# A change to a kernel

A Trainium2 kernel in raw Bass. Each change is traced through the code before it is run; then its result is given, and at the end why.

## The inputs

The reference program's inputs, by name, type and shape:

~~~text
x: float32 [8, 128, 512]
ctx_4096: float32 [8, 128, 512]
mask_Bx1x4096_ff1: float32 [8, 1, 512]
L0_xattn_Wq: float32 [64, 128]
L0_xattn_bq: float32 [64]
L0_xattn_Wk: float32 [64, 128]
L0_xattn_bk: float32 [64]
L0_xattn_Wv: float32 [64, 128]
L0_xattn_bv: float32 [64]
L0_xattn_Wo: float32 [128, 64]
L0_xattn_bo: float32 [128]
L0_ffn_gate_w: float32 [16, 512]
L0_ffn_bias: float32 [16]
L0_ffn_Wg: float32 [16, 256, 512]
L0_ffn_Wu: float32 [16, 256, 512]
L0_ffn_Wd: float32 [16, 512, 256]
L0_ffn_Sg: float32 [256, 512]
L0_ffn_Su: float32 [256, 512]
L0_ffn_Sd: float32 [512, 256]
L1_xattn_Wq: float32 [512, 512]
L1_xattn_bq: float32 [512]
L1_xattn_Wk: float32 [512, 512]
L1_xattn_bk: float32 [512]
L1_ffn_W: float32 [512, 512]
L1_ffn_bias: float32 [512]
L1_ffn_calib_min: float32 [512]
L1_ffn_calib_max: float32 [512]
L2_xattn_Wq: float32 [512, 512]
L2_xattn_Wk: float32 [512, 128]
L2_xattn_Wv: float32 [512, 128]
L2_xattn_Wo: float32 [512, 512]
L2_ffn_A: float32 [8, 16, 512]
L2_ffn_B: float32 [8, 512, 16]
L2_ffn_Wr: float32 [8, 512]
L2_ffn_br: float32 [8]
L3_ffn_gate_w: float32 [512, 8]
L3_ffn_up_w: float32 [512, 1024]
L3_ffn_down_w: float32 [1024, 512]
L3_ffn_fc1_w: float32 [512, 256]
L3_ffn_fc2_w: float32 [256, 512]
L3_ffn_expert_w: float32 [256, 256]
L3_ffn_ln_gamma: float32 [512]
L3_ffn_ln_beta: float32 [512]
~~~

## The kernel

This version passes the check below. Parts that the changes do not touch are left out, as marked.

~~~python
import concourse.bass as bass
from concourse import mybir
from contextlib import ExitStack
F32 = mybir.dt.float32
F32R = mybir.dt.float32r
BF16 = mybir.dt.bfloat16
ALU = mybir.AluOpType
ACT = mybir.ActivationFunctionType
AX = mybir.AxisListType
P = 128
B = 8
D = 512
# ... lines 13 to 20 left out
class Core:
    def __init__(self, nc, ctx, dram):
        self.nc, self.ctx, self.dram, self.sems = nc, ctx, dram, []
        self.x = ctx.enter_context(nc.sbuf_tensor("x_res", [P, B, D], F32))
        self.ident = ctx.enter_context(nc.sbuf_tensor("ident", [P, P], F32))
# ... lines 26 to 55 left out
def sbuf(nc, scope, name, shape, dt=F32):
    return scope.enter_context(nc.sbuf_tensor(name, shape, dt))
class Norm:
    def __init__(self, core, scope, name, stat=None, mv=None, rs=None):
        self.core = core
# ... lines 61 to 72 left out
    def scale(self, pool, b):
# ... lines 74 to 83 left out
class Ahead(Norm):
# ... lines 85 to 88 left out
    def pool(self, pool):
        for b in range(B):
            self.scale(pool, b)
# ... lines 92 to 95 left out
def load_inputs_in(core, lay):
# ... lines 97 to 100 left out
    with nc.Block() as block:
# ... lines 102 to 112 left out
        def _(pool):
            pool.memset(core.ident[:, :], 0.0).then_inc(const_ready, 1)
# ... lines 115 to 117 left out
            pool.affine_select(out=core.ident[:, :], in_=core.ident[:, :],
# ... lines 119 to 129 left out
class NormTurned:
    def __init__(self, core, scope, name, hi, lo, bank=0, rows=2):
        self.core, self.hi, self.lo, self.first_bank, self.rows = core, hi, lo, bank, rows
# ... lines 133 to 145 left out
    def pe(self, pe, batches=range(B)):
        for b in batches:
# ... lines 148 to 150 left out
            for c in range(NC):
                mm = pe.transpose(self.core.psum[:, self.first_bank + b % 2, c * P:(c + 1) * P],
                                  self.xn[:, b % self.rows, c * P:(c + 1) * P], self.core.ident[:, :])
# ... lines 154 to 171 left out
        self.core, self.name, self.pieces, self.raw = core, name, pieces, core.raw
# ... lines 173 to 213 left out
A0_WIN, A0_HEADS, A0_DH = 128, 8, 8
A0_DK = A0_HEADS * A0_DH
A0_SLOT, A0_GROUPS = 32, 2
A0_PER_GROUP = A0_HEADS // A0_GROUPS
A0_WINS = D // A0_WIN
A0_MAX_ROW, A0_MASK_ROW = 24, 25
# ... lines 220 to 223 left out
A0_FIRST = (0, A0_GROUPS * P, 2 * A0_GROUPS * P, 2 * A0_GROUPS * P + A0_DK,
            2 * A0_GROUPS * P + 2 * A0_DK, 2 * A0_GROUPS * P + 2 * A0_DK + A0_COLS)
def l0_attention(core):
    nc, dram, ps = core.nc, core.dram, core.psum
    scale = float(A0_DH) ** -0.5
    with ExitStack() as lay:
        on_all = sbuf(nc, lay, "a0_on_all", [P, B, A0_WINS, A0_DK])
# ... lines 231 to 239 left out
        with ExitStack() as part:
# ... lines 241 to 243 left out
            xn = sbuf(nc, part, "a0_xn", [P, 2, D])
            q_lo = sbuf(nc, part, "a0_q_sel", [P, D], F32R)
            q = sbuf(nc, part, "a0_q", [P, 2, D], F32R)
            kf = sbuf(nc, part, "a0_kf", [P, 2, D])
# ... lines 248 to 254 stand in the diff
            ahead = Ahead(core, part, "a0")
            zeroed = core.sem("a0_zeroed")
            xn_ready = core.sem("a0_xn_ready")
            mask_ready = core.sem("a0_mask_ready")
# ... lines 259 to 262 left out
            q_ready = core.sem("a0_q_ready")
            kf_ready = core.sem("a0_kf_ready")
            k_sel_ready = core.sem("a0_k_sel_ready")
            k_ready = core.sem("a0_k_ready")
            v_ready = core.sem("a0_v_ready")
            scores_done = core.sem("a0_scores_done")
            max_ready = core.sem("a0_max_ready")
            max_turned = core.sem("a0_max_turned")
            q_max_ready = core.sem("a0_q_max_ready")
            keyed_done = core.sem("a0_keyed_done")
            exp_ready = core.sem("a0_exp_ready")
            pv_done = core.sem("a0_pv_done")
            o_ready = core.sem("a0_o_ready")
            o_turned = core.sem("a0_o_turned")
            rec_ready = core.sem("a0_rec_ready")
            on_ready = core.sem("a0_on_ready")
# ... lines 279 to 283 left out
            Q_BANK, K_BANK, V_BANK, M_BANK, S_BANK = 0, 1, 2, 3, 4
            GELU_BANK, OUT_BANK = 4, 6
            UNITS = B * A0_GROUPS
            STEPS = 2 * UNITS
            PAIR = 2 * A0_SLOT
# ... lines 289 to 291 left out
                return late_mask[:, b - HB, :]
            def key_mask(eng, b, ready, before):
                eng.tensor_scalar(mask_of(b), mask_of(b), 0.0, cols[:, C_MASKC:C_MASKC + 1], ALU.is_gt,
                                  ALU.mult).then_inc(ready, 1)
# ... lines 296 to 307 stand in the diff
                    for h in range(HALVES):
                        part_b = slice(h * B // HALVES, (h + 1) * B // HALVES)
                        sp.dma_start(ctx[:, part_b, :], dram["ctx"][part_b].rearrange("b p s -> p b s"))\
                          .then_inc(ctx_loaded[h], 16)
# ... lines 312 to 317 left out
                    sp.wait_ge(proj_done, UNITS)
                    sp.wait_ge(v_ready, B)
                    sp.wait_ge(kf_ready, UNITS)
                    core.prefetch(sp, "a0")
                @block.gpsimd
                def _(pool):
# ... lines 324 to 330 stand in the diff
                    pool.wait_ge(cols_ready, 1)
                    for b in range(B):
                        if b >= HB:
                            pool.wait_ge(mask_loaded, 16)
                        if b >= 1:
                            key_mask(pool, b, mask_ready, 2 * b - 2)
                        for g in range(A0_GROUPS):
                            u = A0_GROUPS * b + g
                            pool.wait_ge(k_sel_ready, u + 1)
                            if u >= 2:
                                pool.wait_ge(keyed_done, 2 * u - 2)
                            pool.tensor_tensor(k[:, u % 2, :], kf[:, u % 2, :],
                                               k_hi[:, u % 2, :].bitcast(F32),
                                               ALU.subtract).then_inc(k_ready, 1)
                    ahead.pool(pool)
# ... lines 346 to 352 stand in the diff
                            act.wait_ge(q_ready, u)
# ... lines 354 to 383 stand in the diff
                            act.wait_ge(out_done, b - 1)
                        act.activation(gl[:, b % 2, :], ps[0:A0_DK, GELU_BANK + b % 2, :], ACT.Gelu)\
                           .then_inc(gelu_ready, 1)
                @block.vector
                def _(dve):
                    def normalise(b):
                        if b >= 2:
                            dve.wait_ge(proj_done, A0_GROUPS * (b - 1))
                        dve.tensor_scalar(xn[:, b % 2, :], core.x[:, b, :], core.mean(b),
                                          core.rstd(b), ALU.subtract, ALU.mult).then_inc(xn_ready, 1)
                    def stack(u):
                        b, g = divmod(u, A0_GROUPS)
# ... lines 396 to 402 left out
                        dve.scalar_tensor_tensor(out=kf[:, u % 2, :], in0=ps[:, K_BANK, :],
                                                 scalar=cols[:, C_BK + g:C_BK + g + 1],
                                                 in1=mask_of(b), op0=ALU.add,
                                                 op1=ALU.mult).then_inc(kf_ready, 1)
                        dve.wait_ge(q_sel_ready, u + 1)
                        if u >= 2:
                            dve.wait_ge(keyed_done, 2 * u - 2)
                        dve.scalar_tensor_tensor(out=q[:, u % 2, :], in0=ps[:, Q_BANK, :],
                                                 scalar=cols[:, C_BQ + g:C_BQ + g + 1],
                                                 in1=q_lo[:, :].bitcast(F32), op0=ALU.add,
                                                 op1=ALU.subtract).then_inc(q_ready, 1)
                    def values_biased(b):
                        dve.wait_ge(v_done, b + 1)
                        dve.wait_ge(zeroed, 3)
                        if b >= 2:
                            dve.wait_ge(pv_done, A0_GROUPS * (b - 1))
                        dve.tensor_tensor(
                            v[:, b % 2, :, :, 0:A0_DH],
                            ps[:, K_BANK, 0:A0_WINS * A0_DK].rearrange(
                                "p (w h d) -> p w h d", w=A0_WINS, h=A0_HEADS),
                            bv.rearrange("p (h d) -> p h d", h=A0_HEADS).unsqueeze(1)
                            .broadcast_to([P, A0_WINS, A0_HEADS, A0_DH]),
                            ALU.add).then_inc(v_ready, 1)
                    def divide(u):
                        b, g = divmod(u, A0_GROUPS)
                        dve.wait_ge(o_turned, u + 1)
                        dve.reciprocal(rec[:, :, :], turned_o()[:, :, :, A0_DH]).then_inc(rec_ready, 1)
                        dve.wait_ge(rec_ready, u + 1)
                        dve.tensor_tensor(
                            on_all[:, b, :, :].rearrange("p w (h d) -> p w h d", h=A0_HEADS)
                            [:, :, A0_PER_GROUP * g:A0_PER_GROUP * (g + 1), :],
                            turned_o()[:, :, :, 0:A0_DH],
                            rec[:, :, :].unsqueeze(3).broadcast_to([P, A0_WINS, A0_PER_GROUP, A0_DH]),
                            ALU.mult).then_inc(on_ready, 1)
# ... lines 437 to 475 stand in the diff
                        dve.scalar_tensor_tensor(out=tmp[:, b % 2, :], in0=ps[:, OUT_BANK + b % 2, :],
                                                 scalar=cols[:, C_BO:C_BO + 1], in1=out_mask[:, b, :],
                                                 op0=ALU.add, op1=ALU.mult).then_inc(tmp_ready, 1)
                        dve.wait_ge(tmp_ready, b + 1)
# ... lines 480 to 484 left out
                def _(pe):
                    def project(u):
                        b, g = divmod(u, A0_GROUPS)
                        pe.wait_ge(xn_ready, b + 1)
                        if u >= 1:
# ... lines 490 to 558 stand in the diff
                        pe.wait_ge(on_ready, A0_GROUPS * (b + 1))
                        if b >= 2:
                            pe.wait_ge(gelu_ready, b - 1)
                        for w in range(A0_WINS):
                            mm = pe.transpose(ps[0:A0_DK, GELU_BANK + b % 2, w * A0_WIN:(w + 1) * A0_WIN],
                                              on_all[:, b, w, :], core.ident[:, :])
                        mm.then_inc(on_turned, 1)
                    def project_out(b):
                        pe.wait_ge(gelu_ready, b + 1)
                        if b >= 2:
                            pe.wait_ge(tmp_ready, b - 1)
# ... lines 570 to 595 stand in the diff
                        if b + 1 < B:
                            turn_back(b + 1)
                        project_out(b)
F0_E, F0_TOPK, F0_I = 16, 4, 256
# ... lines 600 to 608 left out
def l0_ffn(core):
    nc, dram, ps = core.nc, core.dram, core.psum
    with ExitStack() as lay:
# ... lines 612 to 624 left out
        slot_no, tile_no, expert_no, tokens_no, lower, row_no, spare = (const[:, i:j] for i, j in zip(at, at[1:]))
        before_f = sbuf(nc, lay, "f0_before_f", [P, 2 * P])
        before = sbuf(nc, lay, "f0_before", [P, 2 * P], BF16)
# ... lines 628 to 716 left out
        def job_place(j):
            half, ic = divmod(j, F0_IC)
            return ic, slice(half * F0_HALF, (half + 1) * F0_HALF)
        with nc.Block() as block:
# ... lines 721 to 870 left out
            def _(dve):
# ... lines 872 to 910 left out
                def put():
# ... lines 912 to 916 left out
                    after(dve.tensor_tensor(earlier[:, :, :], lower.rearrange("p (e f) -> p e f", e=F0_E),
# ... lines 918 to 948 left out
                def send(b):
                    n = slice(b * F0_TOPK, (b + 1) * F0_TOPK)
# ... lines 951 to 1036 left out
            def _(pe):
                def job(j):
# ... lines 1039 to 1041 left out
                    for n in range(2):
                        out = ps[:, 2 * (j % 2) + n, :]
                        w = slice(ic * P, (ic + 1) * P)
# ... lines 1045 to 1048 left out
                def down():
                    pe.wait_ge(dn_lo_ready, 1)
                    for b in range(B):
# ... lines 1052 to 1055 left out
                        rows = slice(b * P, (b + 1) * P)
# ... lines 1057 to 1061 left out
                def logits():
                    pe.wait_ge(gate_lo_ready, 1)
                    pe.wait_ge(turned.lo_ready, B)
                    for h in range(HALVES):
                        rows = slice(h * HT, (h + 1) * HT)
# ... lines 1067 to 1070 left out
                def turn_logits():
                    pe.wait_ge(logit_ready, HALVES)
                    for b in range(B):
                        mm = pe.transpose(ps[:, LOGITS, b * F0_E:(b + 1) * F0_E],
                                          logit[:, b * P:(b + 1) * P], core.ident[0:F0_E, 0:F0_E])
# ... lines 1076 to 1093 left out
                def tile_turn(t):
# ... lines 1095 to 1097 left out
                    for c in range(NC):
                        mm = pe.transpose(ps[:, X_BANK + t % 2, c * P:(c + 1) * P],
                                          t_rows[:, t % F0_BUFS, c * P:(c + 1) * P], core.ident[:, :])
                    mm.then_inc(t_turned, 1)
                def tile_gu(t):
# ... lines 1103 to 1106 left out
                    for c in range(NC):
                        n = slice(c * 2 * F0_I, (c + 1) * 2 * F0_I)
# ... lines 1109 to 1112 left out
                def tile_turn_z(t):
# ... lines 1114 to 1116 left out
                    for c in range(F0_IC):
                        mm = pe.transpose(ps[:, ZT_BANK + t % 2, c * P:(c + 1) * P],
                                          t_z[:, t % 2, c * P:(c + 1) * P], core.ident[:, :])
# ... lines 1120 to 1152 left out
def l1_attention(core):
    nc, dram, ps = core.nc, core.dram, core.psum
    scale = float(D) ** -0.5
    with ExitStack() as lay:
# ... lines 1157 to 1189 left out
        exp_ready, inv_ready = core.sem("a1_exp_ready"), core.sem("a1_inv_ready")
# ... lines 1191 to 1193 left out
        S_BANK, T_BANK = 4, 5
        PER_HALF = 2 * NC
        with nc.Block() as block:
# ... lines 1197 to 1206 left out
            def _(act):
                def proj_hi(n):
# ... lines 1209 to 1212 left out
                    act.activation(kq_hi[which][:, m, :], ps[:, 2 + n % 2, :], ACT.Identity,
                                   bias=bias[:, which, m:m + 1], scale=1.0).then_inc(hi_ready, 1)
                def softmax(half):
                    for i in range(HB):
# ... lines 1217 to 1220 left out
                        act.activation(e[:, i, :], ps[:, S_BANK, i * P:(i + 1) * P], ACT.Exp,
                                       bias=shift[:, b:b + 1], scale=scale,
                                       accum_out=total[:, b:b + 1]).then_inc(exp_ready, 1)
# ... lines 1224 to 1253 left out
            def _(pe):
                def project(n):
                    half, which, m = n // PER_HALF, n % PER_HALF // NC, n % NC
                    if n >= 2:
                        pe.wait_ge(lo_ready, n - 1)
                    for c in range(NC):
                        if which == 0:
                            mov = ct_hi[:, c, :], ct_lo[:, c, :]
                        else:
                            rows = slice(half * HT, (half + 1) * HT)
                            mov = hi[:, c, rows], lo[:, c, rows]
                        mm = matmul_split(pe, ps[:, 2 + n % 2, :], w_hi[which][:, c, m * P:(m + 1) * P],
                                          w_lo[which][:, c, m * P:(m + 1) * P], *mov, c == 0, c == NC - 1)
                    mm.then_inc(proj_done, 1)
                def scores(half):
                    pe.wait_ge(lo_ready, PER_HALF * (half + 1))
                    if half:
                        pe.wait_ge(exp_ready, HB * half)
                    for i in range(HB):
                        rows = slice(i * P, (i + 1) * P)
                        for c in range(NC):
                            mm = matmul_split(pe, ps[:, S_BANK, rows], kq_hi[1][:, c, rows],
                                              kq_lo[1][:, c, rows], kq_hi[0][:, c, rows],
                                              kq_lo[0][:, c, rows], c == 0, c == NC - 1)
                    mm.then_inc(scores_done, 1)
                def turn(half):
                    pe.wait_ge(exp_ready, HB * (half + 1))
                    if half:
                        pe.wait_ge(at_lo_ready, half)
                    for i in range(HB):
                        mm = pe.transpose(ps[:, T_BANK, i * P:(i + 1) * P], e[:, i, :], core.ident[:, :])
# ... lines 1285 to 1297 left out
                for n in range(NC):
                    project(n)
# ... lines 1300 to 1302 left out
                for n in range(NC, 2 * NC):
                    project(n)
                scores(0)
                weights.wait(pe, CT1)
                for n in (2 * NC, 2 * NC + 1):
                    project(n)
                turn(0)
                for n in range(2 * NC + 2, 3 * NC):
                    project(n)
                attend(0)
                for n in range(3 * NC, 4 * NC):
                    project(n)
                scores(1)
# ... lines 1316 to 1318 left out
            def _(dve):
# ... lines 1320 to 1326 left out
                def maxima(half):
                    cols = slice(half * HB, (half + 1) * HB)
# ... lines 1329 to 1332 left out
                    dve.tensor_scalar(shift[:, cols], negmax[:, cols], scale, None, ALU.mult)\
                       .then_inc(shift_ready, 1)
                def attn_lo(half):
                    cols = slice(half * HB, (half + 1) * HB)
                    dve.wait_ge(exp_ready, HB * (half + 1))
# ... lines 1338 to 1371 left out
def l1_ffn(core):
    nc, dram, ps = core.nc, core.dram, core.psum
    with ExitStack() as lay:
# ... lines 1375 to 1410 left out
        with nc.Block() as block:
# ... lines 1412 to 1416 left out
            def _(pool):
                pool.tensor_copy(identb[:, :], core.ident[:, :]).then_inc(identb_ready, 1)
                pool.memset(wide[:, :, :], 1.0).then_inc(wide_ones, 1)
                pool.wait_ge(rs_ready, 1)
                for b in range(B):
# ... lines 1422 to 1430 left out
                    if b >= 1:
                        ahead.scale(pool, b - 1)
                ahead.scale(pool, B - 1)
            @block.tensor
            def _(pe):
# ... lines 1436 to 1444 left out
                for m in range(NC):
                    mm = pe.matmul(ps[:, 2, m * P:(m + 1) * P], wide[:, m, :], core.ident[:, :],
# ... lines 1447 to 1471 left out
            def _(act):
                act.wait_ge(negmean_ready, 1)
                for b in range(B):
                    act.activation(xn[:, b, :], core.x[:, b, :], ACT.Identity, bias=negmean[:, b:b + 1],
                                   scale=1.0).then_inc(centred, 1)
# ... lines 1477 to 1494 left out
            def _(dve):
# ... lines 1496 to 1525 left out
                def scales(half):
                    h = slice(half * HB, (half + 1) * HB)
# ... lines 1528 to 1537 left out
                def quantise(b):
                    p, one = b % 2, slice(b, b + 1)
# ... lines 1540 to 1594 left out
def l2_project(core, q_st, k_st, v):
    nc, dram, ps = core.nc, core.dram, core.psum
    with ExitStack() as part:
# ... lines 1598 to 1631 left out
        v_done, v_ready, v_zeroed = core.sem("a2_v_done"), core.sem("a2_v_ready"), core.sem("a2_v_zeroed")
        def stack_tile(n, i):
            kind, half, m = jobs[n]
            rows = slice(half * HT, (half + 1) * HT)
            return k_st[:, i, rows] if kind == "k" else q_st[:, m * A2_REP + i, rows]
        with nc.Block() as block:
# ... lines 1638 to 1652 left out
            def _(act):
# ... lines 1654 to 1658 left out
                def stacks(n):
                    for i in (0, 2):
                        act.wait_ge(stack_done, 4 * n + i + 1)
                        if jobs[n][0] == "k":
                            ins = act.activation(stack_tile(n, i), ps[:, 4 + i, :], ACT.Identity,
                                                 bias=ones_row[:, 0:1], scale=1.0)
# ... lines 1665 to 1686 left out
            def _(dve):
# ... lines 1688 to 1701 left out
                def values(half):
                    dve.wait_ge(v_done, half + 1)
                    dve.wait_ge(v_zeroed, 2)
                    dve.tensor_copy(v[:, half, :, :, 0:A2_DH].rearrange(
                                        "p b c d -> p (b c) d"),
                                    ps[:, half, :].rearrange("p (n d) -> p n d", d=A2_DH)).then_inc(v_ready, 1)
# ... lines 1708 to 1711 left out
                for n in range(len(jobs)):
                    part_of(n)
                    if n == 0:
                        values(0)
                    if n >= 1:
                        stacks(n - 1)
                values(1)
                stacks(len(jobs) - 1)
            @block.tensor
            def _(pe):
                def project(n):
                    kind, half, m = jobs[n]
                    if n >= 2:
                        pe.wait_ge(lo_ready, n - 1)
                    for c in range(NC):
                        w = slice(m * P, (m + 1) * P)
                        if kind == "k":
                            ops = wkv_hi[:, c, w], wkv_lo[:, c, w], ct_hi[:, c, :], ct_lo[:, c, :]
                        else:
                            rows = slice(half * HT, (half + 1) * HT)
                            ops = wq_hi[:, c, w], wq_lo[:, c, w], hi[:, c, rows], lo[:, c, rows]
                        mm = matmul_split(pe, ps[:, 2 + n % 2, :], *ops, c == 0, c == NC - 1)
                    mm.then_inc(proj_done, 1)
# ... lines 1735 to 1745 left out
                def values(half):
                    for i in range(HB):
                        rows = slice(i * P, (i + 1) * P)
                        for c in range(NC):
                            mm = matmul_split(pe, ps[:, half, i * A2_KVD:(i + 1) * A2_KVD],
                                              ct_hi[:, c, rows], ct_lo[:, c, rows],
                                              wkv_hi[:, c, A2_KVD:], wkv_lo[:, c, A2_KVD:],
                                              c == 0, c == NC - 1)
                    mm.then_inc(v_done, 1)
                turned.pe(pe)
                weights.wait(pe, CT0B)
                project(0)
                pe.wait_ge(turned.lo_ready, B)
                values(0)
                weights.wait(pe, WQB)
                for n in range(1, len(jobs)):
                    if n == len(jobs) - 1:
                        weights.wait(pe, CT1B)
                    project(n)
                    if n == len(jobs) - 1:
                        values(1)
                    stacks(n - 1)
                stacks(len(jobs) - 1)
def l2_attend(core, q_st, k_st, v):
    nc, dram, ps = core.nc, core.dram, core.psum
    scale = float(A2_DH) ** -0.5
    with ExitStack() as part:
# ... lines 1773 to 1780 left out
        mx = sbuf(nc, part, "a2_mx", [P, 2 * A2_REP, P])
# ... lines 1782 to 1786 left out
        zeroed = core.sem("a2_zeroed")
        scores_done, max_ready = core.sem("a2_scores_done"), core.sem("a2_max_ready")
        max_turned, q_ready = core.sem("a2_max_turned"), core.sem("a2_q_ready")
        keyed_done, exp_ready = core.sem("a2_keyed_done"), core.sem("a2_exp_ready")
        pv_done, o_ready = core.sem("a2_pv_done"), core.sem("a2_o_ready")
        o_turned, rec_ready, on_ready = (core.sem(f"a2_{n}") for n in ("o_turned", "rec_ready", "on_ready"))
# ... lines 1793 to 1795 left out
        M_BANK, O_BANK, S_BANK, ON_BANK = 0, 2, 4, 3
        def rows_of(b):
            return slice(b * P, (b + 1) * P)
        STEPS = 2 * A2_UNITS
# ... lines 1800 to 1803 left out
        with nc.Block() as block:
# ... lines 1805 to 1808 left out
            def _(pool):
                pool.memset(mx[:, :, :], 0.0).then_inc(zeroed, 1)
# ... lines 1811 to 1813 left out
            def _(act):
                def take_out(u):
                    act.wait_ge(pv_done, u + 1)
                    if u >= 2:
                        act.wait_ge(o_turned, u - 1)
                    act.copy(osb[:, u % 2, :], ps[:, O_BANK + u % 2, :]).then_inc(o_ready, 1)
# ... lines 1820 to 1824 left out
                for s in range(STEPS + 4):
                    u = s // 2
                    if s < STEPS:
                        act.wait_ge(keyed_done, s + 1)
                        if u >= 2:
                            act.wait_ge(pv_done, u - 1)
                        act.activation(e[:, u % 2, 2 * (s % 2):2 * (s % 2) + 2, :],
                                       ps[:, s_bank(s):s_bank(s) + 2, :],
                                       ACT.Exp, scale=scale).then_inc(exp_ready, 1)
# ... lines 1834 to 1838 left out
            def _(dve):
                def take_on(u):
                    b, g = divmod(u, A2_GROUPS)
                    dve.wait_ge(o_turned, u + 1)
                    if u >= 1:
                        dve.wait_ge(on_ready, u)
# ... lines 1845 to 1849 left out
                    dve.tensor_tensor(
# ... lines 1851 to 1854 left out
                        ALU.mult).then_inc(on_ready, 1)
# ... lines 1856 to 1861 left out
                def maximum(s):
                    dve.wait_ge(scores_done, s + 1)
                    tiles = slice(A2_REP * (s % 2), A2_REP * (s % 2 + 1))
                    dve.tensor_reduce(
                        mx[:, tiles, A2_MAX_ROW:P:A2_SLOT].rearrange("p m r -> p r m"),
                        ps[:, s_bank(s):s_bank(s) + 2, :].rearrange("p r (m j) -> p r m j", m=A2_REP),
                        AX.X, ALU.max, negate=True).then_inc(max_ready, 1)
                def lower(s):
                    b, pair = batch_pair(s)
                    dve.wait_ge(max_turned, s + 1)
                    tiles = q_st[:, pair * A2_REP:(pair + 1) * A2_REP, rows_of(b)]
                    dve.tensor_tensor(tiles, ps[:, M_BANK + s % 2, :].rearrange("p (m t) -> p m t", m=A2_REP),
                                      tiles.bitcast(F32), ALU.add).then_inc(q_ready, 1)
                dve.wait_ge(zeroed, 1)
                maximum(0)
                lower(0)
                maximum(1)
                for s in range(STEPS + 4):
                    if s + 1 < STEPS:
                        lower(s + 1)
                    if s % A2_PAIRS == 2 and s >= 6:
                        turned_lo((s - 6) // A2_PAIRS)
                    if s + 2 < STEPS:
                        maximum(s + 2)
                    if s % 2 == 1 and 3 <= s < STEPS + 2:
# ... lines 1887 to 1895 left out
            def _(pe):
                def slot(i):
                    return slice(A2_SLOT * (i % 2), A2_SLOT * (i % 2 + 1))
                def scores(s):
                    b, pair = batch_pair(s)
                    if s >= 2:
                        pe.wait_ge(exp_ready, s - 1)
                    for m in range(A2_REP):
                        for i in range(2):
                            mm = pe.matmul(ps[:, s_bank(s) + i, m * P:(m + 1) * P],
                                           q_st[slot(i), pair * A2_REP + m, rows_of(b)],
                                           k_st[slot(i), pair, rows_of(b)], start=True, stop=True)
                    mm.then_inc(scores_done, 1)
                def turn_max(s):
                    pe.wait_ge(max_ready, s + 1)
                    if s >= 2:
                        pe.wait_ge(q_ready, s - 1)
                    for m in range(A2_REP):
                        mm = pe.transpose(ps[:, M_BANK + s % 2, m * P:(m + 1) * P],
                                          mx[:, A2_REP * (s % 2) + m, :], core.ident[:, :])
                    mm.then_inc(max_turned, 1)
                def keyed(s):
                    b, pair = batch_pair(s)
                    pe.wait_ge(q_ready, s + 1)
                    for i in range(2):
                        mm = pe.matmul(ps[:, s_bank(s) + i, :], k_st[slot(i), pair, rows_of(b)],
                                       q_st[slot(i), pair * A2_REP:(pair + 1) * A2_REP, rows_of(b)],
                                       start=True, stop=True)
                    mm.then_inc(keyed_done, 1)
                def values(s):
                    u = s // 2
                    b, g = divmod(u, A2_GROUPS)
                    pe.wait_ge(exp_ready, s + 1)
                    if u >= 2:
                        pe.wait_ge(on_ready, u - 1)
                    if u % 2 == 1 and b >= 1:
                        pe.wait_ge(ot_lo_ready, b)
                    for i in range(2 * (s % 2), 2 * (s % 2) + 2):
                        mm = pe.matmul(ps[A2_VSLOT * i:A2_VSLOT * (i + 1), O_BANK + u % 2, :],
                                       v[:, b // HB, b % HB, g * A2_PER_GROUP + i, :], e[:, u % 2, i, :],
                                       start=True, stop=True)
                    if s % 2 == 1:
                        mm.then_inc(pv_done, 1)
                def turn_o(u):
                    pe.wait_ge(o_ready, u + 1)
# ... lines 1941 to 1944 left out
                def turn_on(b):
                    pe.wait_ge(on_ready, A2_GROUPS * (b + 1))
# ... lines 1947 to 1981 left out
def l2_ffn(core):
    nc, dram, ps = core.nc, core.dram, core.psum
    with ExitStack() as lay:
# ... lines 1985 to 2008 left out
        shifted_ready, exp_ready, step = (core.sem(f"f2_{n}") for n in ("shifted_ready", "exp_ready", "step"))
# ... lines 2010 to 2018 left out
        with nc.Block() as block:
# ... lines 2020 to 2029 left out
            def _(act):
# ... lines 2031 to 2033 left out
                def take_logit(h):
                    act.wait_ge(logits_done, h + 1)
                    act.activation(logit[:, rows_of(h)], ps[0:F2_H, G_BANK + h, :], ACT.Identity,
                                   bias=br[:, 0:1], scale=1.0).then_inc(logit_ready, 1)
# ... lines 2038 to 2046 left out
                act.activation(weight[:, :, :], weight[:, :, :], ACT.Exp).then_inc(exp_ready, 1)
# ... lines 2048 to 2052 left out
            def _(pe):
# ... lines 2054 to 2058 left out
                def logits(h):
                    pe.wait_ge(turned.lo_ready, HB * (h + 1))
                    product(ps[0:F2_H, G_BANK + h, :], slice(F2_HR, F2_N), h).then_inc(logits_done, 1)
                def lower(h):
                    product(ps[:, LOW_BANK + h, :], slice(0, F2_HR), h).then_inc(low_done, 1)
# ... lines 2064 to 2091 left out
            def _(dve):
# ... lines 2093 to 2107 left out
                dve.wait_ge(exp_ready, 1)
# ... lines 2109 to 2133 left out
def l3_attention(core):
    nc, dram, ps = core.nc, core.dram, core.psum
    scale = float(P) ** -0.5
    with ExitStack() as lay:
# ... lines 2138 to 2161 left out
        exp_ready, inv_ready, e_ready = (core.sem(f"a3_{n}") for n in ("exp_ready", "inv_ready", "e_ready"))
# ... lines 2163 to 2165 left out
        S_BANK, T_BANK, Y_BANK = 0, 2, 4
# ... lines 2167 to 2171 left out
        with nc.Block() as block:
# ... lines 2173 to 2192 left out
            def _(act):
# ... lines 2194 to 2198 left out
                def exp(j):
# ... lines 2200 to 2202 left out
                    act.activation(e[:, j % 2, :], ps[:, S_BANK + j % 2, :], ACT.Exp,
                                   bias=shift[:, j:j + 1], scale=scale,
                                   accum_out=total[:, j:j + 1]).then_inc(exp_ready, 1)
# ... lines 2206 to 2223 left out
            def _(dve):
# ... lines 2225 to 2229 left out
                def maximum(j):
                    dve.wait_ge(scores_done, j + 1)
                    dve.tensor_reduce(negmax[:, j:j + 1], ps[:, S_BANK + j % 2, :], AX.X, ALU.max,
                                      negate=True).then_inc(negmax_ready, 1)
                    dve.wait_ge(negmax_ready, j + 1)
                    dve.tensor_scalar(shift[:, j:j + 1], negmax[:, j:j + 1], scale, None, ALU.mult)\
                       .then_inc(shift_ready, 1)
                def invert(j):
                    dve.wait_ge(exp_ready, j + 1)
                    dve.reciprocal(inv[:, j:j + 1], total[:, j:j + 1]).then_inc(inv_ready, 1)
                def divide(j):
                    dve.wait_ge(inv_ready, j + 1)
                    dve.tensor_scalar(e[:, j % 2, :], e[:, j % 2, :], inv[:, j:j + 1], None, ALU.mult)\
                       .then_inc(e_ready, 1)
# ... lines 2244 to 2274 left out
            def _(pe):
                def scores(j):
                    b, n = divmod(j, NC)
                    if n == 0:
                        pe.wait_ge(q_lo_ready, b + 1)
                        if b % HB == 0:
                            weights.wait(pe, 2 * (b // HB))
                    if j >= 2:
                        pe.wait_ge(exp_ready, j - 1)
                    cols = slice(n * P, (n + 1) * P)
                    matmul_split(pe, ps[:, S_BANK + j % 2, :], c_hi[:, b, cols], c_lo[:, b, cols],
                                 q_hi[:, b % 2, :], q_lo[:, b % 2, :], True, True).then_inc(scores_done, 1)
# ... lines 2287 to 2319 left out
def l3_ffn(core):
    nc, dram, ps = core.nc, core.dram, core.psum
    with ExitStack() as lay:
# ... lines 2323 to 2325 left out
        def pair(name, shape):
            return (sbuf(nc, lay, f"f3_{name}_hi", shape, F32R), sbuf(nc, lay, f"f3_{name}_lo", shape, F32R))
# ... lines 2328 to 2596 left out
        np.arange(P, dtype=f32), np.arange(F0_TILES, dtype=f32), np.arange(F0_E, dtype=f32),
        P * np.arange(B, dtype=f32), tri.reshape(-1))] + [np.arange(P, dtype=f32)[:, None],
        np.arange(P, dtype=f32)[:, None] + P * (np.arange(F0_TILES, dtype=f32) % 4)], 1)
# ... lines 2600 to 2611 left out
        for part in range(3):
# ... lines 2613 to 2634 left out
    ct, rows = dram["ctx_turned"], dram["ctx_rows"]
# ... lines 2636 to 2645 left out
        core = Core(nc, ctx, dram)
        loads = first_loads(dram)
        core.upcoming = loads[LAYERS[0]]
# ... lines 2649 to 2664 left out
        for part in range(3):
# ... lines 2666 to 2701 left out
~~~

## The check

Each version is built for the chip and then run in the instruction-level simulator with its race detector on. The run must end, and the outputs must be finite and agree with the reference within bounds. A version can fail by a data race, a semaphore race, a deadlock, NaN or inf, wrong values, a read of memory that it has not written, or a refusal by the build. The simulator fills memory that was never written with NaN and refuses most reads of bytes that still belong to an earlier tile.

## Change 1, to the kernel above

~~~diff
--- before.py
+++ after.py
@@ -248,7 +248,7 @@
             k_hi = sbuf(nc, part, "a0_k_sel", [P, 2, D], F32R)
             k = sbuf(nc, part, "a0_k", [P, 2, D], F32R)
             v = sbuf(nc, part, "a0_v", [P, 2, A0_WINS, A0_HEADS, A0_SLOT])
-            mx = sbuf(nc, part, "a0_mx", [P, 2, A0_WINS, P])
+            mx = sbuf(nc, part, "a0_mx", [P, A0_WINS, P])
             e = sbuf(nc, part, "a0_e", [P, 2, A0_PER_GROUP, D])
             osb = sbuf(nc, part, "a0_osb", [P, 2, D])
             rec = sbuf(nc, part, "a0_rec", [P, A0_WINS, A0_PER_GROUP])
@@ -296,12 +296,10 @@
                 eng.wait_ge(ready, before + 1)
                 eng.tensor_scalar(mask_of(b), mask_of(b), cols[:, C_MASKA:C_MASKA + 1], None,
                                   ALU.add).then_inc(ready, 1)
-            def pair_rows(s):
-                return slice(PAIR * (s % 2), PAIR * (s % 2 + 1))
             def s_banks(s):
                 return slice(S_BANK + 2 * (s % 2), S_BANK + 2 * (s % 2) + 2)
             def turned_o():
-                return ps[:, Q_BANK, :].rearrange("p (w r s) -> p w r s", w=A0_WINS, r=A0_PER_GROUP)
+                return ps[:, V_BANK, :].rearrange("p (w r s) -> p w r s", w=A0_WINS, r=A0_PER_GROUP)
             with nc.Block() as block:
                 @block.sync
                 def _(sp):
@@ -324,7 +322,7 @@
                     pool.tensor_copy(cols[:, :], first_cols).then_inc(cols_ready, 1)
                     for i in range(2):
                         pool.memset(v[:, i, :, :, :], 0.0)
-                    pool.memset(mx[:, :, :, :], 0.0).then_inc(zeroed, 1)
+                    pool.memset(mx[:, :, :], 0.0).then_inc(zeroed, 1)
                     pool.wait_ge(zeroed, 1)
                     for i in range(2):
                         pool.memset(v[:, i, :, :, A0_DH:A0_DH + 1], 1.0).then_inc(zeroed, 1)
@@ -346,7 +344,7 @@
                 @block.scalar
                 def _(act):
                     act.wait_ge(cols_ready, 1)
-                    def split(u):
+                    def split_q(u):
                         g = u % A0_GROUPS
                         act.wait_ge(proj_done, u + 1)
                         if u >= 1:
@@ -354,30 +352,39 @@
                         act.activation(q_lo[:, :], ps[:, Q_BANK, :], ACT.Identity,
                                        bias=cols[:, C_SBQ + g:C_SBQ + g + 1],
                                        scale=cols[:, C_SELQ:C_SELQ + 1]).then_inc(q_sel_ready, 1)
+                    def split_k(u):
                         act.wait_ge(kf_ready, u + 1)
                         if u >= 2:
                             act.wait_ge(k_ready, u - 1)
                         act.activation(k_hi[:, u % 2, :], kf[:, u % 2, :], ACT.Copy,
                                        scale=cols[:, C_SELK:C_SELK + 1]).then_inc(k_sel_ready, 1)
+                    def exponent(s):
+                        u = s // 2
+                        act.wait_ge(keyed_done, s + 1)
+                        if u >= 2:
+                            act.wait_ge(pv_done, u - 1)
+                        act.activation(e[:, u % 2, 2 * (s % 2):2 * (s % 2) + 2, :], ps[:, s_banks(s), :],
+                                       ACT.Exp, scale=scale).then_inc(exp_ready, 1)
                     def take_out(u):
                         act.wait_ge(pv_done, u + 1)
                         if u >= 2:
                             act.wait_ge(o_turned, u - 1)
                         act.copy(osb[:, u % 2, :], ps[:, V_BANK, :]).then_inc(o_ready, 1)
-                    split(0)
-                    split(1)
-                    for s in range(STEPS + 1):
-                        u = s // 2
-                        if s < STEPS:
-                            act.wait_ge(keyed_done, s + 1)
-                            if u >= 2:
-                                act.wait_ge(pv_done, u - 1)
-                            act.activation(e[:, u % 2, 2 * (s % 2):2 * (s % 2) + 2, :], ps[:, s_banks(s), :],
-                                           ACT.Exp, scale=scale).then_inc(exp_ready, 1)
-                        if s % 2 == 0 and s >= 2:
+                    split_q(0)
+                    split_k(0)
+                    split_q(1)
+                    split_k(1)
+                    split_q(2)
+                    for u in range(UNITS + 1):
+                        if u < UNITS:
+                            exponent(2 * u)
+                            exponent(2 * u + 1)
+                        if u >= 1:
                             take_out(u - 1)
-                        if s % 2 == 1 and u + 2 < UNITS:
-                            split(u + 2)
+                        if u + 2 < UNITS:
+                            split_k(u + 2)
+                        if u + 3 < UNITS:
+                            split_q(u + 3)
                     for b in range(B):
                         act.wait_ge(on_turned, b + 1)
                         if b >= 2:
@@ -437,39 +444,38 @@
                     def maximum(s):
                         dve.wait_ge(scores_done, s + 1)
                         dve.tensor_reduce(
-                            mx[:, s % 2, :, PAIR * (s % 2) + A0_MAX_ROW:PAIR * (s % 2 + 1):A0_SLOT].rearrange(
+                            mx[:, :, PAIR * (s % 2) + A0_MAX_ROW:PAIR * (s % 2 + 1):A0_SLOT].rearrange(
                                 "p w r -> p r w"),
                             ps[:, s_banks(s), :].rearrange("p r (w j) -> p r w j", w=A0_WINS),
                             AX.X, ALU.max, negate=True).then_inc(max_ready, 1)
-                    def lower(s):
-                        u = s // 2
-                        dve.wait_ge(max_turned, s + 1)
+                    def lower(u):
+                        dve.wait_ge(max_turned, u + 1)
                         dve.wait_ge(q_ready, u + 1)
-                        half = q[pair_rows(s), u % 2, :]
-                        dve.tensor_tensor(half, ps[pair_rows(s), M_BANK, :], half.bitcast(F32), ALU.add)\
+                        dve.tensor_tensor(q[:, u % 2, :], ps[:, M_BANK, :], q[:, u % 2, :].bitcast(F32), ALU.add)\
                            .then_inc(q_max_ready, 1)
                     normalise(0)
                     dve.wait_ge(cols_ready, 1)
                     key_mask(dve, 0, first_mask_ready, 0)
                     stack(0)
+                    stack(1)
+                    normalise(1)
                     maximum(0)
-                    lower(0)
-                    stack(1)
                     maximum(1)
                     values_biased(0)
-                    for s in range(STEPS + 3):
-                        if s + 1 < STEPS:
-                            lower(s + 1)
-                        if s % 2 == 1 and s // 2 + 2 < UNITS:
-                            stack(s // 2 + 2)
-                        if s + 2 < STEPS:
-                            maximum(s + 2)
-                        if s % 4 == 2 and (s + 2) // 4 < B:
-                            values_biased((s + 2) // 4)
-                        if s % 4 == 0 and s // 4 + 1 < B:
-                            normalise(s // 4 + 1)
-                        if s % 2 == 0 and s >= 4:
-                            divide((s - 4) // 2)
+                    for u in range(UNITS + 1):
+                        if u < UNITS:
+                            lower(u)
+                        if u + 2 < UNITS:
+                            stack(u + 2)
+                        if u % 2 == 1 and (u + 1) // 2 < B:
+                            values_biased((u + 1) // 2)
+                        if u % 2 == 0 and u // 2 + 2 < B:
+                            normalise(u // 2 + 2)
+                        if u + 1 < UNITS:
+                            maximum(2 * u + 2)
+                            maximum(2 * u + 3)
+                        if u >= 1:
+                            divide(u - 1)
                     dve.wait_ge(out_mask_loaded, 16)
                     for b in range(B):
                         dve.wait_ge(out_done, b + 1)
@@ -490,69 +496,64 @@
                             pe.wait_ge(q_ready, u)
                             pe.wait_ge(kf_ready, u)
                         if u >= 2:
-                            pe.wait_ge(v_ready, (u + 1) // 2)
-                        if u >= 4:
-                            pe.wait_ge(on_ready, u - 3)
+                            pe.wait_ge(v_ready, u // 2)
                         pe.matmul(ps[:, K_BANK, :], wk[:, g * P:(g + 1) * P], xn[:, b % 2, :], start=True, stop=True)
                         pe.matmul(ps[:, Q_BANK, :], wq[:, g * P:(g + 1) * P], xn[:, b % 2, :], start=True,
                                   stop=True).then_inc(proj_done, 1)
                     def project_values(b):
                         pe.wait_ge(ctx_loaded[b * HALVES // B], 16)
-                        pe.wait_ge(kf_ready, max(2 * b + 1, 2))
+                        pe.wait_ge(kf_ready, A0_GROUPS * (b + 1))
                         for w in range(A0_WINS):
                             mm = pe.matmul(ps[:, K_BANK, w * A0_DK:(w + 1) * A0_DK],
                                            ctx[:, b, w * A0_WIN:(w + 1) * A0_WIN], wv,
                                            start=True, stop=True)
                         mm.then_inc(v_done, 1)
-                    def heads(s):
+                    def heads(slots):
                         for w in range(A0_WINS):
-                            for r in (2 * (s % 2), 2 * (s % 2) + 1):
+                            for r in slots:
                                 yield (slice(A0_SLOT * r, A0_SLOT * (r + 1)), r, w,
                                        slice(w * A0_WIN, (w + 1) * A0_WIN))
+                    def pair(s):
+                        return 2 * (s % 2), 2 * (s % 2) + 1
                     def scores(s):
                         u = s // 2
                         pe.wait_ge(q_ready, u + 1)
                         pe.wait_ge(k_ready, u + 1)
                         if s >= 2:
                             pe.wait_ge(exp_ready, s - 1)
-                        for rows, r, w, win in heads(s):
+                        for rows, r, w, win in heads(pair(s)):
                             mm = pe.matmul(ps[:, S_BANK + r, win], q[rows, u % 2, win],
                                            k[rows, u % 2, win], start=True, stop=True)
                         mm.then_inc(scores_done, 1)
-                    def turn_max(s):
-                        pe.wait_ge(max_ready, s + 1)
-                        if s >= 1:
-                            pe.wait_ge(q_max_ready, s)
+                    def turn_max(u):
+                        pe.wait_ge(max_ready, 2 * u + 2)
+                        if u >= 1:
+                            pe.wait_ge(q_max_ready, u)
                         for w in range(A0_WINS):
                             mm = pe.transpose(ps[:, M_BANK, w * A0_WIN:(w + 1) * A0_WIN],
-                                              mx[:, s % 2, w, :], core.ident[:, :])
+                                              mx[:, w, :], core.ident[:, :])
                         mm.then_inc(max_turned, 1)
                     def keyed(s):
                         u = s // 2
-                        pe.wait_ge(q_max_ready, s + 1)
-                        for rows, r, w, win in heads(s):
+                        pe.wait_ge(q_max_ready, u + 1)
+                        for rows, r, w, win in heads(pair(s)):
                             mm = pe.matmul(ps[:, S_BANK + r, win], k[rows, u % 2, win],
                                            q[rows, u % 2, win], start=True, stop=True)
                         mm.then_inc(keyed_done, 1)
-                    def values(s):
-                        u = s // 2
+                    def values(u):
                         b, g = divmod(u, A0_GROUPS)
-                        pe.wait_ge(exp_ready, s + 1)
+                        pe.wait_ge(exp_ready, 2 * u + 2)
                         pe.wait_ge(v_ready, b + 1)
                         if u >= 1:
-                            pe.wait_ge(o_ready, u)
-                        for rows, r, w, win in heads(s):
+                            pe.wait_ge(on_ready, u)
+                        for rows, r, w, win in heads(range(A0_PER_GROUP)):
                             mm = pe.matmul(ps[rows, V_BANK, win], v[:, b % 2, w, A0_PER_GROUP * g + r, :],
                                            e[:, u % 2, r, win], start=True, stop=True)
-                        if s % 2 == 1:
-                            mm.then_inc(pv_done, 1)
+                        mm.then_inc(pv_done, 1)
                     def turn_outputs(u):
                         pe.wait_ge(o_ready, u + 1)
-                        pe.wait_ge(q_ready, min(u + 4, UNITS))
-                        if u >= 1:
-                            pe.wait_ge(on_ready, u)
                         for w in range(A0_WINS):
-                            mm = pe.transpose(ps[:, Q_BANK, w * A0_WIN:(w + 1) * A0_WIN],
+                            mm = pe.transpose(ps[:, V_BANK, w * A0_WIN:(w + 1) * A0_WIN],
                                               osb[:, u % 2, w * A0_WIN:(w + 1) * A0_WIN], core.ident[:, :])
                         mm.then_inc(o_turned, 1)
                     def turn_back(b):
@@ -570,26 +571,29 @@
                         pe.matmul(ps[:, OUT_BANK + b % 2, :], wo[:, :], gl[:, b % 2, :], start=True,
                                   stop=True).then_inc(out_done, 1)
                     project(0)
+                    project(1)
                     scores(0)
-                    project(1)
-                    turn_max(0)
                     scores(1)
                     project_values(0)
-                    for s in range(STEPS + 3):
-                        if s < STEPS:
-                            keyed(s)
-                        if 1 <= s <= STEPS:
-                            values(s - 1)
-                        if s + 1 < STEPS:
-                            turn_max(s + 1)
-                        if s % 2 == 1 and s // 2 + 2 < UNITS:
-                            project(s // 2 + 2)
-                        if s % 4 == 2 and (s + 2) // 4 < B:
-                            project_values((s + 2) // 4)
-                        if s + 2 < STEPS:
-                            scores(s + 2)
-                        if s % 2 == 0 and s >= 4:
-                            turn_outputs((s - 4) // 2)
+                    project(2)
+                    turn_max(0)
+                    for u in range(UNITS + 1):
+                        if u < UNITS:
+                            keyed(2 * u)
+                            keyed(2 * u + 1)
+                        if u >= 1:
+                            values(u - 1)
+                        if u % 2 == 1 and (u + 1) // 2 < B:
+                            project_values((u + 1) // 2)
+                        if u + 1 < UNITS:
+                            scores(2 * u + 2)
+                            scores(2 * u + 3)
+                        if u >= 1:
+                            turn_outputs(u - 1)
+                        if u + 3 < UNITS:
+                            project(u + 3)
+                        if u + 1 < UNITS:
+                            turn_max(u + 1)
                     pe.wait_ge(loaded, 16)
                     turn_back(0)
                     for b in range(B):
~~~

### Trace

1. Hunks in order.
 - `mx` loses its two-slot axis: [P, 4, 128].
 - `pair_rows` goes; `turned_o` moves from Q_BANK (0) to V_BANK (2).
 - The `mx` memset takes three dims.
 - ACT: `split` becomes `split_q`/`split_k`; `exponent` becomes a function; the loop runs per unit u, 0..16.
 - DVE: `lower` covers 128 rows per unit; the loop runs per unit, `normalise(1)` and `stack(1)` move up.
 - PE: changed waits in `project`, `project_values`, `turn_max`, `keyed`, `values`, `turn_outputs`; new loop order.

2. Shapes. UNITS = 16, STEPS = 32, PAIR = 64. `maximum(s)` writes columns 24, 56 for even s and 88, 120 for odd s, giving [P, 2, 4], equal to the reduced [P, 2 banks, 4 windows]. The two steps of a unit touch disjoint columns of one `mx`; everything else is zero. Transposed, rows 24, 56, 88, 120 of M_BANK hold the negated maxima, the rows the half-wise version added to. `lower` is one PSUM input plus one SBUF input, output F32R, all starting at partition 0: legal. SBUF shrinks by 2 KiB per partition. No remaining printed use of `pair_rows` exists; `heads` callers all pass slots.

3. Is the single `mx` overwritten while PE reads it? `turn_max(u)` waits `max_ready` 2u+2 and increments `max_turned` on its last transpose; the Trainium skill's TensorE page says matmuls complete in program order. `maximum(2u+2)` follows `lower(u)` on DVE, which has `dve.wait_ge(max_turned, u + 1)`. For u=0: `maximum(2)` after max_turned 1. Closed. First write against the Pool memset: the Pool passes `pool.wait_ge(zeroed, 1)` before its first `k_ready`; `scores(0)` waits `k_ready` 1, `maximum(0)` waits `scores_done` 1. Ordered.

4. M_BANK: `turn_max(u)` waits `q_max_ready` u, the completion of `lower(u-1)`, its only reader.

5. Does `lower` alter q while scores still read it? It needs max_turned u+1, hence max_ready 2u+2, hence both scores of u complete. `keyed` waits `q_max_ready` u+1. `stack(u+2)` rewrites q's slot after `keyed_done` 2(u+2)-2 = 2u+2, both keyed steps of u. The order holds both ways.

6. S banks 4..7. `keyed(2u)` overwrites scores that `maximum` has read, through q_max_ready. `scores(2u+2)` waits `exp_ready` 2u+1, so exponent(2u) has left banks 4 and 5; `scores(2u+3)` waits 2u+2 for banks 6 and 7. Each row tile r writes its own bank S_BANK + r, so row tiles do not share one.

7. V_BANK now carries two things. Chain: `values(u)` ends with `pv_done` u+1; `take_out(u)` waits that, copies, increments `o_ready`; `turn_outputs(u)` waits `o_ready` u+1 and overwrites; `divide(u)` waits `o_turned` u+1; `values(u+1)` has `pe.wait_ge(on_ready, u + 1)` in its terms. The multiply is the last read, and the reciprocal was already waited through `rec_ready`. Could take_out(u) read turned data? It precedes turn_outputs(u) by o_ready. No two engines meet there.

8. `values(u)` writes all four 32-row quadrants with K = 128, so all are one row tile; column tiles may share a bank. Nothing accumulates across matmuls, so the `start` clearing is harmless. Its single increment sits on the sixteenth matmul, matching the in-order completion rule. v is protected: `values` waits `v_ready` b+1.

9. Q_BANK and K_BANK. The removed waits (`on_ready` u-3 in project, `q_ready` min(u+4, 16) and `on_ready` in turn_outputs) guarded Q_BANK's turned outputs, which left the bank. `project(u)` still waits `q_ready` u and `kf_ready` u; q_ready follows q_sel_ready, so ACT has read too. K_BANK: `project(2)` waits v_ready 1 after project_values(0); at u=1, `project_values(1)` waits kf_ready 4 (stack(3)), then `project(4)` waits v_ready 2; `project(5)` 5//2 = 2; at u=3 `project(6)` waits 3 after project_values(2). The last, project_values(7), is at u=13, and project(14) went out at u=11 with project(15) at u=12. Is bank content safe there? project_values(7) waits kf_ready 16, stack(15), which is in DVE u=13. The same check at u=1 shows the preceding project is project(3), so the indexing needs correction.

10. Correction: project(u+3) at u=11 is project(14), at u=12 is project(15); at u=13 none remains, and project_values(7) is the last use of K_BANK. In general project_values(b) at u=2b-1 follows project(2b+1) and waits kf_ready 2b+2, exactly that unit. Consistent.

11. Prelude for deadlock. PE project(0); DVE stack(0) with split_q(0); split_k(0) on kf_ready 1; project(1) on q_ready 1; stack(1) with split_q(1); split_k(1); Pool k_ready 2. scores(0), scores(1) go; maxima 0, 1; project_values(0) on kf_ready 2; values_biased(0); project(2) on xn_ready 2 from `normalise(1)`; split_q(2) on proj_done 3; turn_max(0) on max_ready 2.

12. u=0: lower(0); keyed 0, 1; exponents 0, 1; stack(2) on proj_done 3, q_sel_ready 3, keyed_done 2; split_k(2); scores 2, 3 on k_ready 2; project(3) on q_ready 3 and v_ready 1; split_q(3) on proj_done 4; maxima 2, 3; turn_max(1). u=1: lower(1); keyed 2, 3; values(0); stack(3) on proj_done 4, q_sel_ready 4, keyed_done 4; project_values(1) on kf_ready 4; values_biased(1); scores 4, 5 need k_ready 3 from split_k(2); take_out(0); turn_outputs(0); project(4) on xn_ready 3 (normalise(2) at u=0); divide(0). No wait points to a later item of a blocked queue.

13. Middle, u=7: lower(7); keyed_done 16 frees stack(9), whose q_sel_ready 10 is split_q(9) in ACT u=6 on project(9) of PE u=6. values_biased(4) wants pv_done 6, values(5), from PE u=6. values(6) wants on_ready 6, divide(5) of DVE u=6. take_out(6) wants o_turned 5. project(10) wants xn_ready 6, normalise(5) from DVE u=6, and v_ready 5. Pool unit 8 needs k_sel_ready 9 from ACT u=6 and keyed_done 14. Satisfied.

14. Last, u=15/16: split_q reaches 15 at u=12, split_k and stack at 13, turn_max(15) and scores 30, 31 at u=14, values(15), take_out, turn_outputs, divide at u=16. Every count closes. turn_back(0) into bank 4 follows exp_ready 32 on PE.

15. Other reuse: e waits pv_done u-1; osb waits o_turned u-1; xn waits proj_done 2(b-1); k_hi waits k_ready u-1. Each semaphore touched is incremented by one engine. The start of `stack` is left out; its kf and mask guards rest there and its code is unchanged. Earlier `normalise(1)` has the same prerequisites in sight as `normalise(0)`; where the statistics are made is left out.

16. Weighing: no fault is found. The riskiest new access is turning outputs inside V_BANK, closed by `pe.wait_ge(o_ready, u + 1)` and `pe.wait_ge(on_ready, u)`; next is the single `mx`, closed by `dve.wait_ge(max_turned, u + 1)`. The version is expected to pass.

Verdict before the run: it passes the check (chance of passing: 88 in 100).

### Result

The version passed the check.

## Why change 1 passed

A near version deadlocked:

~~~text
DeadlockException: Deadlock detected!
simulate(): machine quiescent with 13 timeline(s) still parked — deadlock:
  Core 0: DVE waits for PE, PE waits for DVE.
  Core 0: DVE is stuck at I-590 (EventSemaphore, just before kernel.py:454): a0_max_turned (Sem124) is 1 and must be >= 2. PE I-1045 (Matmult, kernel.py:533) would add 1, but comes 6 instructions after I-1038, where PE is stuck; 14 more instructions would add to it.
  Core 0: PE is stuck at I-1038 (Matmult, kernel.py:500): a0_v_ready (Sem121) is 1 and must be >= 2. DVE I-601 (TensorTensor, kernel.py:426) would add 1, but comes 7 instructions after I-590, where DVE is stuck; 6 more instructions would add to it.
[cut]
~~~

From that version to this one:

~~~diff
--- before.py
+++ after.py
@@ -497,5 +497,5 @@
                             pe.wait_ge(kf_ready, u)
                         if u >= 2:
-                            pe.wait_ge(v_ready, (u + 1) // 2)
+                            pe.wait_ge(v_ready, u // 2)
                         pe.matmul(ps[:, K_BANK, :], wk[:, g * P:(g + 1) * P], xn[:, b % 2, :], start=True, stop=True)
                         pe.matmul(ps[:, Q_BANK, :], wq[:, g * P:(g + 1) * P], xn[:, b % 2, :], start=True,
@@ -503,5 +503,5 @@
                     def project_values(b):
                         pe.wait_ge(ctx_loaded[b * HALVES // B], 16)
-                        pe.wait_ge(kf_ready, max(2 * b + 1, 2))
+                        pe.wait_ge(kf_ready, A0_GROUPS * (b + 1))
                         for w in range(A0_WINS):
                             mm = pe.matmul(ps[:, K_BANK, w * A0_DK:(w + 1) * A0_DK],
~~~

The easiest place to break is the new order around K_BANK. `project(u + 3)` now precedes `turn_max(u + 1)` in each trip, and `project_values(1)` comes a trip after `project(3)`. The line `pe.wait_ge(v_ready, u // 2)` makes `project(3)` ask only for 1, which `values_biased(0)` supplies in the prelude.

The near version asked for `(u + 1) // 2`, which is 2 at u = 3. Its message has PE stuck at I-1038 on `a0_v_ready`, 1 where 2 is needed, and DVE stuck at I-590 on `a0_max_turned`, also 1 where 2 is needed. By the line numbers and the counts needed, I-1038 is in `project(3)` and the DVE wait is in `lower(1)`: `turn_max(1)` stands behind the first, `values_biased(1)` behind the second, so neither comes. The rule is from code and message: each queue stops at its unmet wait, so an increment queued behind it never arrives.

The other altered wait fits the same order. `project_values(b)` now follows `project(2b+1)`, so `A0_GROUPS * (b + 1)` waits for that unit's `stack`. The old `max(2 * b + 1, 2)` gives 3 at b = 1 and would not wait for `stack(3)` to read K_BANK; that overwrite was not run.

On a chip. No chip run of this version is shown, and a pass in the simulator leaves that open.

The trace in hindsight. The forecast was right. Step 12 decided it: `project(3)` "on q_ready 3 and v_ready 1", ahead of `turn_max(1)`, is exactly where the near version stopped. Steps 9 and 10 closed K_BANK.

Step 9's "so the indexing needs correction" is false: `project(3)` before `project_values(1)` and `project(15)` before `project_values(7)` both fit 2b+1, and step 10 restates the same trips. The other counts hold on recount, among them `keyed_done` 16 for `stack(9)` and `on_ready` 6 for `values(6)`.

Step 15 rested on left-out lines for the start of `stack` and for the statistics behind `normalise(1)`; the pass settles both for the simulator only.

To carry over. When a software pipeline is reordered, recompute each semaphore threshold from the new issue order: check that the increment it asks for is not queued behind the waiting instruction through another engine, and that it still covers the last reader of a shared PSUM bank.
